# A change to a kernel

A Trainium2 kernel in raw Bass. Each change is traced through the code before it is run; then its result is given, and at the end why.

## The inputs

From the reference program:

~~~python
kernel_name = 'mk_decoder_preln_d1_seqx_r4_2dd530'
~~~

The reference program's inputs, by name, type and shape:

~~~text
x: float32 [16, 128, 512]
ctx_1024: float32 [16, 128, 256]
L0_attn_Wq: float32 [256, 512]
L0_attn_Wk: float32 [256, 512]
L0_attn_Wkg1: float32 [16, 512]
L0_attn_Wkg2: float32 [256, 16]
L0_attn_bkg2: float32 [256]
L0_attn_Wv: float32 [512, 512]
L0_attn_Wg: float32 [512, 512]
L0_attn_bg: float32 [512]
L0_attn_Wo: float32 [512, 512]
L0_xattn_Wq: float32 [512, 512]
L0_xattn_bq: float32 [512]
L0_xattn_Wk: float32 [256, 512]
L0_xattn_bk: float32 [512]
L0_xattn_Wv: float32 [256, 512]
L0_xattn_bv: float32 [512]
L0_xattn_Wkv_dca: float32 [256, 1024]
L0_xattn_bkv_dca: float32 [1024]
L0_xattn_qn_w: float32 [32]
L0_xattn_qn_b: float32 [32]
L0_xattn_kn_w: float32 [32]
L0_xattn_kn_b: float32 [32]
L0_xattn_kn_dca_w: float32 [32]
L0_xattn_kn_dca_b: float32 [32]
L0_xattn_Wo: float32 [512, 512]
L0_xattn_bo: float32 [512]
L0_ffn_Wg: float32 [512, 4]
L0_ffn_bg: float32 [4]
L0_ffn_W1: float32 [4, 512, 2048]
L0_ffn_W2: float32 [4, 2048, 512]
~~~

## The kernel

This version passes the check below. Parts that the changes do not touch are left out, as marked.

~~~python
from contextlib import ExitStack
import concourse.bass as bass
from concourse import mybir
ALU = mybir.AluOpType
ACT = mybir.ActivationFunctionType
AX = mybir.AxisListType
F32 = mybir.dt.float32
F16 = mybir.dt.float16
I32 = mybir.dt.int32
U16 = mybir.dt.uint16
def decoder_layer(nc, stage_out, x, ctx_t, dca_t, w_attn, w_ctx, w_kg2, b_kg2, b_g, b_q, b_kv, b_dca,
                  cols_n, b_o, w_gate, b_gate, w1, w2, out):
    B, L, D = x.shape
    P = 128
    KC = D // P
# ... lines 16 to 49 left out
    with ExitStack() as ctx:
# ... lines 51 to 57 left out
        ident = keep("ident", [P, P])
# ... lines 59 to 84 left out
        head_cols = sb("head_cols", [P, 6])
# ... lines 86 to 140 left out
        qraw = sb("qraw", [P, D])
        qsq = sb("qsq", [P, HEADS, DV + 1])
        qT = sb("qT", [P, KC, L])
# ... lines 144 to 166 left out
        dca32 = flat(qT).rearrange("p (k n) -> p k n", k=CC)
        dca_h = flat(ch).rearrange("p (k n) -> p k n", k=CC)
        dca_l = flat(cl).rearrange("p (k n) -> p k n", k=CC)
        dca_o = [qraw[:, :], flat(pT[2]), flat(kT), vx[1][:, :]]
# ... lines 171 to 253 left out
        psum_all = ctx.enter_context(nc.psum_tensor("ps", [P, 4 * 1024], F32))
# ... lines 255 to 258 left out
        c0, c1 = psum[3][:, 0:512], psum[3][:, 512:1024]
        SCORE_PS = (b1, b0, a0, d0)
        CROSS_PS = (b0, d1, c0, c1)
# ... lines 262 to 288 left out
        qn_r, qT_ps, qT_r = map(sem, ("qn_r", "qT_ps", "qT_r"))
# ... lines 290 to 318 left out
        def after(eng, signal, b, nth=1, per=1, ago=0):
            if not isinstance(b, int) or b >= ago:
                eng.wait_ge(signal, per * (b - ago) + nth)
        def first(b, n):
            return isinstance(b, int) and b == n
        def turn_bank(n):
            return b1 if n >= 5 and n % 2 else a0
        def on(stage, step, *args):
            if stage:
                step(stage, *args)
        def reload_group(b):
            return [g for g, bs in enumerate(RELOADS) if b in bs][0]
        def pipeline(eng, body, drain, first={}):
            def fixed(t):
                return [(t - k, (t - k) % 2, (t - k) // 2) if 0 <= t - k < B else None for k in range(LAGS)]
            for t in range(LAGS):
                if t in first:
                    first[t]()
# ... lines 337 to 351 left out
        CENTRED = {4: 2 * KC + 2, 5: 2 * KC + 4, "kv bias": 2 * KC + 6, 6: 2 * KC + 8, "q bias": 2 * KC + 10}
# ... lines 353 to 368 left out
        consts_b = [(bq_sb[:, :], b_q.partition_broadcast(BROW)), (bo_sb[:, :], b_o.partition_broadcast(P)),
                    (bkv_sb[0:KEYS, :], b_kv.partition_broadcast(KEYS)), (bkv_sb[KEYS:P, :], b_dca.partition_broadcast(NDCA)),
                    (head_cols[:, :], cols_n), *[(wgate_sb[:, k, 0:E], w_gate[:, k * P:(k + 1) * P].rearrange("e p -> p e")) for k in range(KC)],
# ... lines 372 to 400 left out
        def _(sp):
# ... lines 402 to 414 left out
            with nc.allow_non_contiguous_dma(reason="the bias of the decay as a row"):
# ... lines 416 to 531 left out
        def _(pool):
            pool.memset(ident[:, :], 0.0).then_inc(pool_const, 1)
# ... lines 534 to 547 left out
            pool.affine_select(out=ident[:, :], in_=ident[:, :], compare_op=ALU.not_equal, fill=1.0, base=0,
# ... lines 549 to 555 left out
            def deviation(s, n):
                b, par, half = s
                after(pool, stat[n], b, nth=3, per=3)
                pool.tensor_tensor(vare[n][:, :], aggr[n][:, 1:2], eps_row[:, n:n + 1], ALU.add).then_inc(dev[n], 1)
# ... lines 560 to 563 left out
                if n == 0 and first(b, 1):
# ... lines 565 to 575 left out
            def k_decay(s):
# ... lines 577 to 585 left out
                if first(b, 0):
                    centre(4)
                if first(b, 1):
# ... lines 589 to 598 left out
            def k_bias(s):
# ... lines 600 to 602 left out
                if first(b, 0):
                    pool.wait_ge(cent, CENTRED["kv bias"])
                pool.tensor_tensor(kraw[:, :], kraw[:, :], bkv_sb[:, 0:D], ALU.add).then_inc(kb_r, 1)
            def v_bias(s):
# ... lines 607 to 609 left out
                pool.tensor_tensor(vx[par][:, :], vx[par][:, :], bkv_sb[:, D:2 * D], ALU.add).then_inc(vb_r, 1)
            def out_bias(s):
                b, par, half = s
                after(pool, xn2_r, b)
                pool.tensor_tensor(x_all[:, seq(b)], x_all[:, seq(b)], bo_sb[:, :], ALU.add).then_inc(xbo_r, 1)
# ... lines 615 to 730 left out
        def _(act):
            def split_hi(n):
# ... lines 733 to 737 left out
                for src, hi, lo in split_parts(n):
                    last = act.activation(hi, src, ACT.Copy, scale=WS)
                last.then_inc(stage_hi, 1)
            def weights_attention():
                act.wait_ge(consts_a1_in, 16 * len(consts_a1))
                act.activation(wkg1h[:, :, 0:DK], KG_STAGE, ACT.Copy, scale=WS).then_inc(stage_hi, 1)
            def second_hi():
                act.wait_ge(dca_in, 16)
                act.activation(dca_h, dca32, ACT.Copy, scale=XS).then_inc(dca_split, 1)
                split_hi(4)
            def second_out():
                for t in range(4):
                    act.wait_ge(dca_ps, t + 1)
                    act.activation(dca_o[t], psum[2 + t // 2][:, (t % 2) * 512:(t % 2 + 1) * 512], ACT.Copy, scale=UN).then_inc(dca_out, 1)
# ... lines 752 to 754 left out
            def take(dst, ps, scale, done):
                act.activation(dst, ps, ACT.Copy, scale=scale).then_inc(done, 1)
            def cols(ps):
                return ps.rearrange("p (k n) -> p k n", k=KC)
            def x_hi(s):
                after(act, xt_ps, s[0])
                take(xth[:, :, :], cols(a0), XS, xth_r)
                if first(s[0], 0):
                    split_hi(0)
            def kg1_out(s):
                after(act, kg1_ps, s[0])
                if first(s[0], 0):
                    act.wait_ge(pool_const, 5)
                act.activation(kg1[:, :], a1[:, 0:L], ACT.Identity, scale=UN, bias=kg_one[:, :]).then_inc(kg1_r, 1)
                if first(s[0], 0):
                    split_hi(1)
            def log_sigmoid(s):
                b, par, half = s
                after(act, kg2_ps, b)
                act.activation(zl[:, :], a0[:, 0:QK], ACT.Abs).then_inc(lsig, 1)
                after(act, lsig, b, nth=1, per=3)
                act.activation(zl[:, :], zl[:, :], ACT.Exp, scale=-1.0).then_inc(lsig, 1)
                after(act, lsig, b, nth=2, per=3)
                act.activation(zl[:, :], zl[:, :], ACT.Ln, bias=1.0).then_inc(lsig, 1)
                if first(b, 0):
                    split_hi(2)
            def q_decay(s):
                after(act, sums, s[0], nth=3, per=3)
                act.activation(eq[:, :], dq[:, :], ACT.Exp, scale=1.0 / NORM).then_inc(eq_r, 1)
                if first(s[0], 1):
                    second_out()
            def k_decay(s):
                after(act, dk_r, s[0])
                act.activation(dk[:, :, :], dk[:, :, :], ACT.Exp, scale=1.0 / NORM).then_inc(dke_r, 1)
                if first(s[0], 0):
                    split_hi(3)
                if first(s[0], 1):
                    split_hi(6)
            def v_out(s):
                b, par, half = s
                after(act, v_ps, b)
                take(v[par][:, :], a1, UN, v_r)
            def gate_sigmoid(s):
                b, par, half = s
                after(act, gf_r, b, nth=2, per=2)
                act.activation(ge[:, :], ge[:, :], ACT.Exp, scale=-1.0).then_inc(ge_r, 1)
                after(act, ge_r, b, nth=1, per=3)
                act.activation(ge[:, :], ge[:, :], ACT.Ln, bias=1.0).then_inc(ge_r, 1)
                after(act, ge_r, b, nth=2, per=3)
                act.activation(ge[:, :], ge[:, :], ACT.Exp, scale=-1.0).then_inc(ge_r, 1)
                if first(b, 0):
                    split_hi(5)
            def ramp_hi(s):
                if first(s[0], 0):
                    second_hi()
            def row_norm(s, n, dst, done):
                b, par, half = s
                after(act, dev[n], b, nth=3, per=3)
                if n == 2:
                    after(act, x3_st, b, nth=16, per=16, ago=1)
                act.activation(act_pad[:, n:n + 1], rstd[n][:, :], ACT.Copy)
                act.activation(dst[:, :], x_all[:, seq(b)], ACT.Identity, scale=rstd[n][:, :], bias=shift_row[n][:, :]).then_inc(done, 1)
            def o_out(s):
                after(act, oT_ps, s[0])
                take(oT[:, :, :], cols(b0), 1.0, oT_r)
            def o_square(s):
                square(osq[:, :, 1:DV + 1], heads(b1), o_ps, s[0], hq[0])
            def o_hi(s):
                after(act, ot_ps, s[0])
                take(oth[:, :, :], cols(b0), XS, oth_r)
            def ctx_hi(s):
                b, par, half = s
                after(act, ctx_in[par], half, nth=16, per=16)
                after(act, kv_ps, b, nth=2, per=2, ago=1)
                act.activation(cth[:, :, :], ctx32[par][:, :, :], ACT.Copy, scale=XS).then_inc(cth_r, 1)
            def kv_out(s):
                b, par, half = s
                after(act, kv_ps, b, nth=1, per=2)
                take(kraw[0:KEYS, :], c0[0:KEYS], UN, kv_ev)
                after(act, kv_ps, b, nth=2, per=2)
                take(vx[par][0:KEYS, :], c1[0:KEYS], UN, kv_ev)
            def k_square(s):
                square(ksq[:, :, 0:DV], heads(kraw[:, :]), kb_r, s[0], hq[1])
            def k_out(s):
                after(act, kT_ps, s[0])
                act.activation(kT[:, :, 0:KEYS], cols(c0)[:, :, 0:KEYS], ACT.Identity, scale=head_cols[:, 2:3], bias=head_cols[:, 3:4])
                act.activation(kT[:, :, KEYS:L], cols(c0)[:, :, KEYS:L], ACT.Identity, scale=head_cols[:, 4:5], bias=head_cols[:, 5:6]).then_inc(kT_r, 1)
            def x2_hi(s):
                after(act, x2_ps, s[0])
                take(x2h[:, :, :], cols(c0), XS, x2h_r)
                if first(s[0], 0):
                    split_hi(7)
            def q_square(s):
                b, par, half = s
                if isinstance(b, int) and b == 0:
                    act.wait_ge(dca_stored, 64)
                after(act, q_ps, b)
# ... lines 852 to 858 stand in the diff
                half_p = pr[par][:, rnd * 1024:(rnd + 1) * 1024]
                act.activation(half_p, half_p, ACT.Exp, scale=XSCALE).then_inc(exp_r[rnd], 1)
            def p_out(s, r):
                after(act, pT_ps, s[0], nth=r + 1, per=4)
                take(pT[r][:, :, :], cols(d0 if r % 2 else d1), 1.0, pT_r)
            def c_hi(s):
                after(act, pv_ps, s[0])
                take(ch[:, :, :], cols(d1), XS, ch_r)
            def rows_out(n):
                act.wait_ge(x3_ps, n + 1)
                if n >= 2:
                    act.wait_ge(part_ps, n - 1)
                elif n == 1:
                    act.wait_ge(qk_r, B)
                take(rows_T[n % 2], turn_bank(n), 1.0, x3T_r)
            def parts_out(n):
                act.wait_ge(part_ps, n + 1)
                take(lgT[:, :], a1[:, 0:L], 1.0, part_r)
            def body(s):
                on(s[2], k_square)
                on(s[1], ramp_hi)
                on(s[0], row_norm, 0, xn, xn_r)
                on(s[2], q_square)
                on(s[3], p_out, 0)
                on(s[3], p_out, 1)
                on(s[0], x_hi)
                on(s[1], o_out)
                on(s[3], p_out, 2)
                on(s[3], p_out, 3)
                on(s[2], k_out)
# ... lines 889 to 894 stand in the diff
                on(s[0], v_out)
                on(s[0], q_decay)
                on(s[1], o_hi)
                on(s[0], k_decay)
                on(s[3], row_norm, 2, xn3, xn3_r)
                on(s[2], exponents, 1)
                on(s[1], kv_out)
                on(s[1], row_norm, 1, xn2, xn2_r)
                on(s[0], ctx_hi)
                on(s[1], x2_hi)
            def head_deviation(s, n):
                after(act, hv[n], s[0])
                act.activation(hln[n][:, :], hvar[n][:, :], ACT.Ln, bias=0.0).then_inc(hdev[n], 1)
                after(act, hdev[n], s[0], nth=1, per=2)
                act.activation(hrs[n][:, :], hln[n][:, :], ACT.Exp, scale=-0.5).then_inc(hdev[n], 1)
            def drain(p, q, r):
                k_square(q)
                head_deviation(q, 1)
                q_square(q)
                p_out(p, 0)
                head_deviation(q, 2)
                p_out(p, 1)
                o_out(r)
                rows_out(0)
                p_out(p, 2)
                k_out(q)
                p_out(p, 3)
                parts_out(0)
                q_out(q)
                rows_out(1)
                c_hi(p)
                o_square(r)
                head_deviation(r, 0)
                gate_sigmoid(r)
                parts_out(1)
                rows_out(2)
                parts_out(2)
                rows_out(3)
                o_hi(r)
                exponents(q, 0)
                exponents(q, 1)
                parts_out(3)
                kv_out(r)
                row_norm(r, 1, xn2, xn2_r)
                rows_out(4)
                x2_hi(r)
                k_square(r)
                rows_out(5)
                head_deviation(r, 1)
                parts_out(4)
                row_norm(p, 2, xn3, xn3_r)
                q_square(r)
                parts_out(5)
                rows_out(6)
                head_deviation(r, 2)
                k_out(r)
                rows_out(7)
                parts_out(6)
                p_out(q, 0)
                p_out(q, 1)
                q_out(r)
                parts_out(7)
                rows_out(8)
                p_out(q, 2)
                p_out(q, 3)
                c_hi(q)
                exponents(r, 0)
                parts_out(8)
                rows_out(9)
                exponents(r, 1)
                parts_out(9)
                rows_out(10)
                rows_out(11)
                parts_out(10)
                parts_out(11)
                rows_out(12)
                p_out(r, 0)
                p_out(r, 1)
                p_out(r, 2)
                p_out(r, 3)
# ... lines 975 to 988 left out
            def split_piece(e, n):
                _, dst, _, k = w_piece(e, n)
                act.wait_ge(*loaded(e, n))
                act.activation(dst, staging(e, n).rearrange("p (k n) -> p k n", k=k), ACT.Copy, scale=WS).then_inc(w_hi, 1)
            def tokens_hi(e):
                for t in range(4):
                    act.wait_ge(xgT_ps, 4 * e + (t + 1))
                    act.activation(xgh[:, :, t * P:(t + 1) * P], cols(psum[t % 2][:, 0:512]),
                                   ACT.Copy, scale=XS).then_inc(xgh_r, 1)
            def gelu(e, f):
# ... lines 999 to 1002 left out
                act.activation(hg[f % NH], H_PS[f % NH], ACT.Gelu, scale=UN).then_inc(hg_r, 1)
# ... lines 1004 to 1024 left out
        def _(pe):
            def mm3(o, lh, ll, rh, rl, first, last):
                nc.tensor.matmul(o, lh, rh, start=first, stop=False)
                nc.tensor.matmul(o, lh, rl, start=False, stop=False)
                return nc.tensor.matmul(o, ll, rh, start=False, stop=last)
            def turn(ps, src, done):
                for c in range(KC):
                    last = nc.tensor.transpose(ps[:, c * P:(c + 1) * P], src[:, c * P:(c + 1) * P], ident[:, :])
                last.then_inc(done, 1)
            def rows(ps, xh, xl, col, done, opens=True, ks=range(KC)):
                for k in ks:
                    last = mm3(ps, xh[:, k, :], xl[:, k, :], wh[:, k, col:col + D], wl[:, k, col:col + D], opens and k == 0, k == KC - 1)
                if k == KC - 1:
                    last.then_inc(done, 1)
            def second_kv():
                pe.wait_ge(stage_lo, LOWS.index(4) + 2)
                pe.wait_ge(dca_split, 2)
                for t in range(4):
                    ps = psum[2 + t // 2][:, (t % 2) * 512:(t % 2 + 1) * 512]
                    tok = slice((t // 2) * P, (t // 2 + 1) * P)
                    col = slice((t % 2) * D, (t % 2 + 1) * D)
                    for k in range(CC):
                        last = mm3(ps, dca_h[:, k, tok], dca_l[:, k, tok], dca_w[0][k][:, col], dca_w[1][k][:, col], k == 0, k == CC - 1)
# ... lines 1048 to 1051 left out
            def warm(n):
                unit = ident[:, :].bitcast(F16)[:, 0:P]
                for i in range(n):
                    nc.tensor.matmul(c1, unit, unit.unsqueeze(1).to_broadcast([P, 4, P]), start=True, stop=True)
            def a1_turn(s):
# ... lines 1057 to 1061 left out
                turn(a0, xn[:, :], xt_ps)
                if first(b, 0):
                    warm(10)
            def a1_kg1(s):
# ... lines 1066 to 1074 left out
                if first(b, 0):
# ... lines 1076 to 1086 left out
            def a1_kg2(s):
# ... lines 1088 to 1093 left out
                last.then_inc(kg2_ps, 1)
                if first(b, 0):
                    warm(5)
            def a1_v(s):
                b, par, half = s
                weights(b, 0)
                rows(a1, xth, xtl, C_V, v_ps)
                if first(b, 1):
                    second_kv()
            def a1_g(s, ks):
                b, par, half = s
                weights(b, 2)
                after(pe, v_r, b)
                rows(a1, xth, xtl, C_G, g_ps, ks=ks)
            def a2_scores(s):
                b, par, half = s
                after(pe, qk_r, b)
                for c in range(2):
                    for i in reversed(range(NBLK)):
                        for r in range(4):
                            rw = slice(32 * r, 32 * r + 32)
                            w = max(KTW[i], 3 * BLK)
                            o = SCORE_PS[r][0:w, c * 256:(c + 1) * 256].rearrange("p (e t) -> p e t", e=2)[:, :, i * BLK:(i + 1) * BLK]
                            last = nc.tensor.matmul(o, kt[par][rw, c, KTO[i]:KTO[i] + w],
                                                    qeo[par][rw, c * NBLK + i, :, :], start=True, stop=True)
                last.then_inc(sc_ps, 1)
            def a2_o(s):
                b, par, half = s
                after(pe, scm_r, b, nth=MASKS, per=MASKS)
                after(pe, v_r, b)
                sc = scm[:, :].rearrange("p (r c e t) -> p r c e t", r=4, c=2, e=2)
                for h in range(HEADS):
                    j, e = h // 2, h % 2
                    n, c = h % 4, h // 4
                    last = nc.tensor.matmul(b0[n * DV:(n + 1) * DV, c * L:(c + 1) * L], v[par][:, h * DV:(h + 1) * DV],
                                            sc[:, j % 4, j // 4, e, :], start=True, stop=True)
                last.then_inc(oT_ps, 1)
            def a2_o_turn(s):
                after(pe, oT_r, s[0])
                turn(b1, oT[:, :, :].rearrange("p k n -> p (k n)"), o_ps)
            def a2_turn(s):
                after(pe, og_r, s[0])
                if not first(s[0], B - 1):
                    after(pe, shift, s[0], nth=2, per=4, ago=1)
                turn(b0, od[:, :], ot_ps)
            def a2_wo(s):
                b, par, half = s
                weights(b, 3)
                after(pe, otl_r, b)
                rows(b1, oth, otl, C_O, wo_ps)
            def b1_kv(s):
                b, par, half = s
                weights(b, 5)
                if isinstance(b, int) and b == 0:
                    pe.wait_ge(dca_out, 4)
                after(pe, ctl_r, b)
                after(pe, shift, b, nth=4, per=4, ago=1)
                for n, ps in enumerate((c0, c1)):
                    col = slice(n * D, (n + 1) * D)
                    for k in range(CC):
                        last = mm3(ps[0:KEYS, :], cth[:, k, :], ctl[:, k, :], wch[:, k, col], wcl[:, k, col], k == 0, k == CC - 1)
                    last.then_inc(kv_ps, 1)
            def b1_x(s):
                b, par, half = s
                after(pe, xn2_r, b)
                after(pe, kv_ev, b, nth=1, per=2)
                turn(c0, xn2[:, :], x2_ps)
            def b1_q(s):
                b, par, half = s
                weights(b, 6)
                after(pe, kv_ev, b, nth=2, per=2)
                if isinstance(b, int) and b == 0:
                    pe.wait_ge(bq_r, 2)
                nc.tensor.matmul(c1, row_w[:, :], bq16[:, :], start=True, stop=False)
                after(pe, x2l_r, b)
                rows(c1, x2h, x2l, C_XQ, q_ps, False)
            def b1_kT(s):
                after(pe, kn_r, s[0])
                turn(c0, kraw[:, :], kT_ps)
            def b1_qT(s):
                b, par, half = s
                after(pe, qn_r, b)
                after(pe, kT_r, b)
# ... lines 1177 to 1183 stand in the diff
                        rw = slice(32 * r, 32 * r + 32)
                        last = nc.tensor.matmul(CROSS_PS[r][:, c * P:c * P + L], qT[rw, c, :], kT[rw, c, :], start=True, stop=True)
                last.then_inc(xs_ps, 1)
            def b1_scores_round(s, rnd):
                b, par, half = s
# ... lines 1189 to 1195 stand in the diff
                        last = nc.tensor.matmul((c0, c1)[r % 2][:, c * P:c * P + L], qT[rw, c, :], kT[rw, c, :], start=True, stop=True)
                last.then_inc(xs_ps, 1)
            def b2_turn(s, r):
                b, par, half = s
                after(pe, pr_r[r // 2], b)
                if r >= 2:
                    after(pe, pT_r, b, nth=r - 1, per=4)
                elif r == 1:
                    after(pe, x2_r, b, ago=1)
                    if not isinstance(b, int) or b + 2 < B:
                        after(pe, scm_r, b, nth=D0_MASK, per=MASKS, ago=-2)
                else:
                    after(pe, cl_r, b, ago=1)
                ps = d0 if r % 2 else d1
                pg = pr[par][:, :].rearrange("p (m n) -> p m n", n=L)
                for i in range(4):
                    rr, c = 2 * (r // 2) + i % 2, 2 * (r % 2) + i // 2
                    last = nc.tensor.transpose(ps[:, i * L:(i + 1) * L], pg[:, rr * KC + c, :], ident[:, :])
                last.then_inc(pT_ps, 1)
            def b2_pv(s):
                b, par, half = s
                after(pe, pT_r, b, nth=4, per=4)
                after(pe, vb_r, b)
                for h in range(HEADS):
                    c, rr = h // 4, h % 4
                    last = nc.tensor.matmul(d1[32 * rr:32 * rr + 32, c * L:(c + 1) * L], vx[par][:, h * DV:(h + 1) * DV],
                                            pT[2 * (rr // 2) + c // 2][:, 2 * (c % 2) + rr % 2, :], start=True, stop=True)
                last.then_inc(pv_ps, 1)
            def b2_wo(s):
                b, par, half = s
                weights(b, 7)
                after(pe, cl_r, b)
                rows(d0, ch, cl, C_XO, xo_ps)
            def row_turn(n):
                b = ROUTED[n]
                if b < EARLY:
                    g = reload_group(b)
                    pe.wait_ge(x_in[g], 16 * (1 + len(RELOADS[g])))
                else:
                    pe.wait_ge(xn3_r, b + 1)
                if n == 0:
                    pe.wait_ge(scm_r, MASKS * (B - 1) + A0_MASK)
                elif turn_bank(n) is b1 and n == 5:
                    pe.wait_ge(x1_r, B)
                else:
                    pe.wait_ge(x3T_r, n if n < 5 else n - 1)
                turn(turn_bank(n), ring[b % RING] if b < EARLY else xn3[:, :], x3_ps)
            def row_parts(n):
                if n == 0:
                    pe.wait_ge(consts_b_in, 16 * len(consts_b))
                    pe.wait_ge(gf_r, 2 * (B - 1) + 1)
                pe.wait_ge(x3T_r, n + 1)
                x3 = rows_T[n % 2].rearrange("p (k n) -> p k n", k=KC)
                for k in range(KC):
                    last = nc.tensor.matmul(a1[32 * k:32 * k + 32, 0:L], wgate_sb[:, k, :], x3[:, k, :], start=True, stop=True)
                last.then_inc(part_ps, 1)
            def row_logits(n):
                b = ROUTED[n]
                if n == 0:
                    pe.wait_ge(pool_const, 7 + KC)
                pe.wait_ge(part_r, n + 1)
                nc.tensor.matmul(LOGITS[:, b * E:(b + 1) * E], lgT[:, :], sum_e[:, :], start=True, stop=True).then_inc(lg_ps, 1)
            def body(s):
                on(s[1], a2_scores)
                on(s[2], b1_q)
                on(s[3], b2_turn, 0)
                on(s[3], b2_turn, 1)
                on(s[0], a1_turn)
                on(s[1], a2_o)
                on(s[3], b2_turn, 2)
                on(s[3], b2_turn, 3)
                on(s[2], b1_kT)
                on(s[3], b2_pv)
                on(s[0], a1_kg1)
                on(s[1], a2_o_turn)
                on(s[2], b1_qT)
                on(s[0], a1_kg2)
                on(s[2], b1_scores)
                on(s[3], b2_wo)
                on(s[0], a1_v)
# ... lines 1276 to 1278 left out
                if s[1] and first(s[1][0], 0):
# ... lines 1280 to 1285 left out
            def keep_busy(ps, n):
                for i in range(n):
                    nc.tensor.matmul(ps, same_e[:, :, :].rearrange("p e r -> p (e r)"),
# ... lines 1289 to 1408 left out
            def token_turn(e, t):
                if not (isinstance(e, int) and e == 0 and t < 2):
                    pe.wait_ge(xgl_r, 4 * e + (t - 1))
                turn(psum[t % 2][:, 0:512], xg32[:, t, :], xgT_ps)
# ... lines 1413 to 1477 left out
            keep_busy(c1, 26)
            for t in range(4):
                pe.wait_ge(xg_in[t], 16)
                token_turn(0, t)
                keep_busy(c1, 3)
# ... lines 1483 to 1487 left out
        def _(dve):
# ... lines 1489 to 1499 left out
            dve.tensor_scalar(pair_half[:, 0:1], half_id[:, :], -UN / DK, UN, ALU.mult, ALU.add).then_inc(dve_const, 1)
# ... lines 1501 to 1503 left out
            def low(dst, src, scale, hi):
                return dve.scalar_tensor_tensor(dst, src, scale, hi, ALU.mult, ALU.subtract)
            def centre_heads(ap, sums_ap, n):
                dve.tensor_reduce(sums_ap, ap, AX.X, ALU.add).then_inc(cent, 1)
                dve.wait_ge(cent, 2 * n - 1)
                return dve.scalar_tensor_tensor(ap, sums_ap.unsqueeze(len(sums_ap.shape)).to_broadcast(list(sums_ap.shape) + [DV]),
                                                -1.0 / DV, ap, ALU.mult, ALU.add).then_inc(cent, 1)
# ... lines 1511 to 1514 left out
            def means(n):
                dve.wait_ge(stage_in[n % NSTAGE], 16 * (n // NSTAGE + 1))
                for i in range(pieces[n][3]):
                    last = dve.tensor_reduce(cent_mean(n, i), heads(staged(n)[:, i, 0:D]), AX.X, ALU.add)
# ... lines 1519 to 1521 left out
            def split_low(n):
                dve.wait_ge(stage_hi, n + 2)
                for src, hi, lo in split_parts(n):
                    last = low(lo, src, WS, hi)
                last.then_inc(stage_lo, 1)
# ... lines 1527 to 1534 left out
            def bias_kv():
                dve.wait_ge(consts_b_in, 16 * len(consts_b))
                centre_heads(heads(bkv_sb[:, 0:D]), cent_sums[:, 1, :], CENTRED["kv bias"] // 2)
            def bias_q():
                centre_heads(heads(bq_sb[:, :]), cent_sums[0:BROW, 0, :], CENTRED["q bias"] // 2)
                dve.wait_ge(cent, CENTRED["q bias"])
# ... lines 1541 to 1545 left out
            def cols(ps):
                return ps.rearrange("p (k n) -> p k n", k=KC)
# ... lines 1548 to 1558 left out
            def head_var(s, n, sq):
                after(dve, hq[n], s[0])
                dve.tensor_reduce(hvar[n][:, :], sq[:, :, :], AX.X, ALU.add).then_inc(hv[n], 1)
            def head_norm(s, n, dst, src, done, scale=1.0):
                after(dve, hdev[n], s[0], nth=2, per=2)
                dve.scalar_tensor_tensor(heads(dst[:, :]), heads(src), DV ** 0.5 * scale, per_head(hrs[n][:, :]), ALU.mult, ALU.mult).then_inc(done, 1)
            def a1_stats(s):
                b, par, half = s
                if isinstance(b, int):
                    for n in x_loaded(b):
                        dve.wait_ge(x_in[n], 16)
                row_stats(0, x_all[:, seq(b)], b)
                if first(b, 1):
                    second_low()
                if first(b, 0):
                    centre_first()
            def a1_low(s):
                after(dve, xth_r, s[0])
                low(xtl[:, :, :], cols(a0), XS, xth[:, :, :]).then_inc(xtl_r, 1)
                if first(s[0], 0):
                    split_low(0)
                if first(s[0], 1):
                    means(5)
            def a1_weights(s):
                if first(s[0], 0):
                    split_low(1)
            def a1_sums(s):
                b, par, half = s
                after(dve, lsig, b, nth=3, per=3)
                dve.scalar_tensor_tensor(lsg[:, :], a0[:, 0:QK], 0.0, zl[:, :], ALU.min, ALU.subtract).then_inc(sums, 1)
                after(dve, sums, b, nth=1, per=3)
                dve.tensor_tensor_scan(G[:, :], carry[:, :], lsg[:, :], 0.0, ALU.mult, ALU.add).then_inc(sums, 1)
                after(dve, sums, b, nth=2, per=3)
                G3 = G[:, :].rearrange("p (n t) -> p n t", t=BLK)
                m = BLK // 2 - 1
                dve.tensor_tensor(dq[:, :].rearrange("p (n t) -> p n t", t=BLK), G3,
                                  G3[:, :, m:m + 1].to_broadcast([P, 2 * NBLK, BLK]), ALU.subtract).then_inc(sums, 1)
                if first(b, 0):
                    split_low(2)
                    means(4)
                if first(b, 1):
                    means(6)
            def a1_decayed(s):
                b, par, half = s
                after(dve, qk_ps, b)
                after(dve, eq_r, b)
                blocks = lambda ap: ap.rearrange("p (n t) -> p n t", t=BLK)
                for e in range(2):
                    dve.scalar_tensor_tensor(qeo[par][:, :, e, :], blocks(a0[:, 0:QK]), pair_half[:, e:e + 1], blocks(eq[:, :]),
                                             ALU.mult, ALU.mult)
                after(dve, dke_r, b)
                k3 = a0[:, QK:2 * QK].rearrange("p (c t) -> p c t", c=2)
                for i in range(NBLK):
                    w = slice(KTO[i], KTO[i] + KTW[i])
                    last = dve.scalar_tensor_tensor(kt[par][:, :, w], k3[:, :, 0:KTW[i]], GLA_SCALE * UN, dk[:, :, w],
                                                    ALU.mult, ALU.mult)
                last.then_inc(qk_r, 1)
                if first(b, 1):
                    split_low(6)
            def a1_gate(s):
                after(dve, g_ps, s[0])
                dve.scalar_tensor_tensor(gf[:, :], a1, UN, bg_sb[:, :], ALU.mult, ALU.add).then_inc(gf_r, 1)
            def a1_gate_floor(s):
                after(dve, gf_r, s[0], nth=1, per=2)
                dve.tensor_scalar(ge[:, :], gf[:, :], GATE_FLOOR, None, ALU.max).then_inc(gf_r, 1)
                if first(s[0], 0):
                    bias_kv()
            def a2_mask(s, part):
                if part == D0_MASK:
                    wait_apart(sc_ps, s[0] + 1)
                groups = lambda ap: ap.rearrange("p (g t) -> p g t", t=2 * L)
                src, lo, n = {D0_MASK: (d0, 1536, 2), A0_MASK: (a0, 1024, 2), MASKS: (psum[1][:, :], 0, 4)}[part]
                mask = causal[:, :, :].bitcast(I32).rearrange("p e t -> p (e t)").unsqueeze(1).to_broadcast([P, n, 2 * L])
                dve.copy_predicated(groups(scm[:, lo:lo + n * 2 * L]), mask, groups(src)).then_inc(scm_r, 1)
            def a2_norm(s):
                head_norm(s, 0, od, b1, on_r)
            def a2_low(s):
                after(dve, oth_r, s[0])
                low(otl[:, :, :], cols(b0), XS, oth[:, :, :]).then_inc(otl_r, 1)
                if first(s[0], 0):
                    bias_q()
# ... lines 1640 to 1645 stand in the diff
                b, par, half = s
                wait_apart(x1_r, b + 1)
                row_stats(1, x_all[:, seq(b)], b)
            def b1_ctx(s):
                b, par, half = s
                after(dve, cth_r, b)
                low(ctl[:, :, :], ctx32[par][:, :, :], XS, cth[:, :, :]).then_inc(ctl_r, 1)
# ... lines 1653 to 1660 stand in the diff
                after(dve, x2h_r, s[0])
                low(x2l[:, :, :], cols(c0), XS, x2h[:, :, :]).then_inc(x2l_r, 1)
            def b1_q_norm(s):
# ... lines 1664 to 1670 stand in the diff
                dve.wait_ge(xs_ps, 2 * b - EARLY + rnd) if late else after(dve, xs_ps, b)
                s3 = (c0_c1 if rnd or late else b0_d1).rearrange("p (h k) -> p h k", k=L)
                p3 = pr[par][:, rnd * 1024:(rnd + 1) * 1024].rearrange("p (h k) -> p h k", k=L)
                hh8 = slice(rnd * 8, rnd * 8 + 8)
                parts = ((0, slice(0, KEYS), KEYS), (1, slice(KEYS, L), NDCA))
                for n, ks, w in parts:
                    last = dve.tensor_reduce(mx[:, n, hh8], s3[:, :, ks], AX.X, ALU.max)
                last.then_inc(shift, 1)
                after(dve, shift, b, nth=2 * rnd + 1, per=4)
                for n, ks, w in parts:
                    last = dve.tensor_tensor(p3[:, :, ks], s3[:, :, ks], mx[:, n, hh8].unsqueeze(2).to_broadcast([P, 8, w]), ALU.subtract)
                last.then_inc(shift, 1)
            def b1_sums(s, rnd):
                b, par, half = s
                p3 = pr[par][:, rnd * 1024:(rnd + 1) * 1024].rearrange("p (h k) -> p h k", k=L)
                hh8 = slice(rnd * 8, rnd * 8 + 8)
                after(dve, exp_r[rnd], b)
                for n, ks in ((0, slice(0, KEYS)), (1, slice(KEYS, L))):
                    last = dve.tensor_reduce(sm[:, n, hh8], p3[:, :, ks], AX.X, ALU.add)
                last.then_inc(norm[rnd], 1)
                after(dve, norm[rnd], b, nth=1, per=2)
                dve.reciprocal(rc[:, :, hh8], sm[:, :, hh8]).then_inc(norm[rnd], 1)
            def b2_low(s):
                after(dve, ch_r, s[0])
                low(cl[:, :, :], cols(d1), XS, ch[:, :, :]).then_inc(cl_r, 1)
            def b2_residual(s):
                b, par, half = s
                after(dve, xo_ps, b)
                after(dve, xbo_r, b)
                dve.scalar_tensor_tensor(x_all[:, seq(b)], d0, UN, x_all[:, seq(b)], ALU.mult, ALU.add).then_inc(x2_r, 1)
            def b2_stats(s):
                b, par, half = s
                wait_apart(x2_r, b + 1)
                row_stats(2, x_all[:, seq(b)], b)
            def body(s):
                on(s[2], b1_low)
                on(s[0], a1_stats)
                on(s[2], head_var, 1, ksq)
                on(s[1], a2_mask, D0_MASK)
                on(s[1], a2_mask, A0_MASK)
                on(s[1], a2_mask, MASKS)
                on(s[2], head_var, 2, qsq)
                on(s[2], b1_k_norm)
                on(s[1], a1_gate)
                on(s[0], a1_low)
                on(s[1], a1_gate_floor)
                on(s[2], b1_q_norm)
                on(s[3], b2_low)
                on(s[2], b1_q_out)
                on(s[1], head_var, 0, osq)
                on(s[1], b1_ctx)
                on(s[0], a1_weights)
                on(s[2], b1_softmax, 0)
                on(s[1], a2_norm)
                on(s[3], b2_residual)
                on(s[3], b2_stats)
                on(s[0], a1_sums)
                on(s[1], a2_low)
                on(s[2], b1_softmax, 1)
                on(s[1], a2_residual)
                on(s[1], b1_stats)
                on(s[2], b1_sums, 0)
                on(s[0], a1_decayed)
                on(s[2], b1_sums, 1)
            cents = [2 * (KC + len(POOL_CENTRED) + 2)]
            def chained(ins):
                cents[0] += 1
                ins.then_inc(cent, 1)
                dve.wait_ge(cent, cents[0])
            def refined(s, n):
                after(dve, hdev[n], s[0], nth=2, per=2)
                chained(dve.scalar_tensor_tensor(newton[n][:, :], hvar[n][:, :], 0.0, hrs[n][:, :], ALU.add, ALU.mult))
                chained(dve.scalar_tensor_tensor(newton[n][:, :], newton[n][:, :], -0.5, hrs[n][:, :], ALU.mult, ALU.mult))
                chained(dve.scalar_tensor_tensor(hrs[n][:, :], newton[n][:, :], 1.5, hrs[n][:, :], ALU.add, ALU.mult))
            def last_probs(s):
                b, par, half = s
                after(dve, norm[1], b, nth=2, per=2)
                p3 = pr[par][:, 1024:2048].rearrange("p (h k) -> p h k", k=L)
                for n, ks, w in ((0, slice(0, KEYS), KEYS), (1, slice(KEYS, L), NDCA)):
                    last = dve.tensor_tensor(p3[:, :, ks], p3[:, :, ks], rc[:, n, 8:16].unsqueeze(2).to_broadcast([P, 8, w]), ALU.mult)
# ... lines 1751 to 1807 left out
            link(dve.tensor_tensor(lg, LOGITS.rearrange("p (b e) -> p b e", e=E), bgate_sb[:, :].unsqueeze(1).to_broadcast([P, B, E]), ALU.add))
# ... lines 1809 to 1815 left out
            link(dve.tensor_tensor(flat(cmp_gt), flat(cmp_gt), flat(cmp_eq), ALU.add))
            link(dve.tensor_reduce(rank[:, :, :], cmp_gt[:, :, :, :], AX.X, ALU.add))
# ... lines 1818 to 1821 left out
            link(dve.tensor_reduce(l2[:, :], ohl[:, :, :], AX.X, ALU.add))
# ... lines 1823 to 1825 left out
            link(dve.tensor_scalar(den[:, :], ed[:, :], 1.0, None, ALU.add))
# ... lines 1827 to 1831 left out
            link(dve.tensor_tensor(score[:, :, :], score[:, :, :], sc2[:, :, :], ALU.add))
# ... lines 1833 to 1852 left out
            def candidates(n):
                part, shift_by, R = ROUNDS[n]
                return dve.scalar_tensor_tensor(cand[n % 2][:, 0:R, :], step_id[:, 0:R, :], float(2 ** shift_by),
                                                thr_half[:, part, :].unsqueeze(1).to_broadcast([P, R, E]), ALU.mult, ALU.add)
# ... lines 1857 to 1894 left out
            link(dve.tensor_tensor_scan(flat4(running), flat4(restart), total, 0.0, ALU.mult, ALU.add))
            all_gt = running[:, 0, :, B - 1]
            link(dve.tensor_tensor(flat4(place), flat4(running), total, ALU.subtract))
            link(dve.tensor_tensor(flat4(place), flat4(place), within, ALU.add))
            dve.tensor_scalar(ties[:, :], all_gt, -1.0, float(CAP), ALU.mult, ALU.add)
            dve.tensor_tensor(slot1[:, :], slot0[:, :], all_gt, ALU.add)
            link(dve.tensor_tensor(pos_gt[:, :, :], place[:, 0], per_e(slot0[:, :]), ALU.add))
            link(dve.tensor_tensor(take[:, :, :], place[:, 1], per_e(ties[:, :]), ALU.is_le))
            dve.tensor_tensor(take[:, :, :], take[:, :, :], picked[:, 1], ALU.mult)
            link(dve.tensor_tensor(pos_eq[:, :, :], place[:, 1], per_e(slot1[:, :]), ALU.add))
            dve.tensor_tensor(pos_gt[:, :, :], pos_gt[:, :, :], picked[:, 0], ALU.mult)
            link(dve.tensor_tensor(pos_eq[:, :, :], pos_eq[:, :, :], take[:, :, :], ALU.mult))
            link(dve.scalar_tensor_tensor(posT[:, :, :], pos_gt[:, :, :], FAR, pos_eq[:, :, :], ALU.add, ALU.add))
# ... lines 1908 to 1934 left out
            def token_slots():
                link(dve.tensor_scalar(taken[:, :, :], rank[:, :, :], 2.0, None, ALU.is_lt))
                link(dve.tensor_copy(upto[:, :, 0], taken[:, :, 0]))
                for e in range(1, E):
                    link(dve.tensor_tensor(upto[:, :, e], upto[:, :, e - 1], taken[:, :, e], ALU.add))
                for k in range(2):
                    link(dve.scalar_tensor_tensor(by_id[k][:, :, :], upto[:, :, :], float(k + 1), taken[:, :, :], ALU.is_equal, ALU.mult))
                for k in range(2):
                    link(dve.tensor_tensor(sel_k[:, :, :], by_id[k][:, :, :], posT[:, :, :].rearrange("p e b -> p b e"), ALU.mult))
                    link(dve.tensor_reduce(idx[:, k, :], sel_k[:, :, :], AX.X, ALU.add))
# ... lines 1945 to 1947 left out
            def token_weights():
                for k in range(2):
                    link(dve.tensor_tensor(sel_k[:, :, :], by_id[k][:, :, :], score[:, :, :], ALU.mult))
                    link(dve.tensor_reduce(w_raw[:, k, :], sel_k[:, :, :], AX.X, ALU.add))
# ... lines 1952 to 1958 left out
            def tokens_low(e):
                for t in range(4):
                    dve.wait_ge(xgh_r, 4 * e + (t + 1))
                    tk = slice(t * P, (t + 1) * P)
                    low(xgl[:, :, tk], cols(psum[t % 2][:, 0:512]), XS, xgh[:, :, tk]).then_inc(xgl_r, 1)
# ... lines 1964 to 1973 left out
            def last_results():
# ... lines 1975 to 1977 left out
                for t in range(CAP // P):
# ... lines 1979 to 1982 left out
                    dve.scalar_tensor_tensor(y_sb[:, t, :], psum[2 + t // 2][:, (t % 2) * 512:(t % 2 + 1) * 512], slot_w[:, t:t + 1],
                                             xg32[:, t, :], ALU.mult, ALU.add).then_inc(y_ev, 1)
# ... lines 1985 to 2022 left out
            def combine(k, b):
# ... lines 2024 to 2026 left out
                dve.scalar_tensor_tensor(x_all[:, b * D:(b + 1) * D], yg[b], wk[:, k, b:b + 1],
                                         x_all[:, b * D:(b + 1) * D], ALU.mult, ALU.add).then_inc(comb, 1)
# ... lines 2029 to 2072 left out
~~~

## The check

Each version is built for the chip and then run in the instruction-level simulator with its race detector on. The run must end, and the outputs must be finite and agree with the reference within bounds. A version can fail by a data race, a semaphore race, a deadlock, NaN or inf, wrong values, a read of memory that it has not written, or a refusal by the build. The simulator fills memory that was never written with NaN and refuses most reads of bytes that still belong to an earlier tile.

## Change 1, to the kernel above

~~~diff
--- before.py
+++ after.py
@@ -852,7 +852,10 @@
                 act.activation(qsq[:, :, 0:DV], heads(c1), ACT.Square, scale=UN).then_inc(hq[2], 1)
             def q_out(s):
                 after(act, qT_ps, s[0])
-                act.activation(qT[:, :, :], cols(c0), ACT.Identity, scale=head_cols[:, 0:1], bias=head_cols[:, 1:2]).then_inc(qT_r, 1)
+                act.activation(qT[:, :, :], cols(c0), ACT.Identity, scale=head_cols[:, 0:1], bias=head_cols[:, 1:2]).then_inc(qT_r, 2)
+            def q_out_half(s):
+                after(act, qT_ps, s[0])
+                act.activation(qT[:, 2:4, :], cols(c0)[:, 2:4, :], ACT.Identity, scale=head_cols[:, 0:1], bias=head_cols[:, 1:2]).then_inc(qT_r, 1)
             def exponents(s, rnd):
                 b, par, half = s
                 after(act, shift, b, nth=2 * rnd + 2, per=4)
@@ -889,6 +892,7 @@
                 on(s[3], c_hi)
                 on(s[0], kg1_out)
                 on(s[1], o_square)
+                on(s[2], q_out_half)
                 on(s[0], log_sigmoid)
                 on(s[1], gate_sigmoid)
                 on(s[2], exponents, 0)
@@ -1177,7 +1181,7 @@
                 turn(c0, qraw[:, :], qT_ps)
             def b1_scores(s):
                 b, par, half = s
-                after(pe, qT_r, b)
+                after(pe, qT_r, b, nth=2, per=2)
                 after(pe, cl_r, b, ago=1)
                 for c in range(KC):
                     for r in range(4):
@@ -1189,7 +1193,7 @@
                 if rnd:
                     after(pe, shift, b, nth=2, per=4)
                 else:
-                    after(pe, qT_r, b)
+                    after(pe, qT_r, b, nth=2, per=2)
                 for c in range(KC):
                     for r in (2 * rnd, 2 * rnd + 1):
                         rw = slice(32 * r, 32 * r + 32)
@@ -1640,6 +1644,8 @@
                     split_low(5)
             def a2_residual(s):
                 b, par, half = s
+                if first(b, 1):
+                    split_low(7)
                 after(dve, wo_ps, b)
                 dve.scalar_tensor_tensor(x_all[:, seq(b)], b1, UN, x_all[:, seq(b)], ALU.mult, ALU.add).then_inc(x1_r, 1)
             def b1_stats(s):
@@ -1653,8 +1659,6 @@
                 if first(b, 0):
                     split_low(4)
                     split_low(3)
-                if first(b, 1):
-                    split_low(7)
             def b1_k_norm(s):
                 head_norm(s, 1, kraw, kraw[:, :], kn_r)
             def b1_low(s):
@@ -1664,7 +1668,7 @@
                 head_norm(s, 2, qraw, c1, qn_r, UN)
             def b1_q_out(s):
                 after(dve, qT_ps, s[0])
-                dve.tensor_scalar(qT[:, :, :], cols(c0), head_cols[:, 0:1], head_cols[:, 1:2], ALU.mult, ALU.add).then_inc(qT_r, 1)
+                dve.tensor_scalar(qT[:, 0:2, :], cols(c0)[:, 0:2, :], head_cols[:, 0:1], head_cols[:, 1:2], ALU.mult, ALU.add).then_inc(qT_r, 1)
             def b1_softmax(s, rnd):
                 b, par, half = s
                 late = isinstance(b, int) and b > EARLY
~~~

### Trace

1. The hunks, in order.
   - ACT `q_out`: `qT_r` now rises by 2. New `q_out_half` reads `cols(c0)[:, 2:4, :]`, writes `qT[:, 2:4, :]`, adds 1.
   - ACT `body`: `on(s[2], q_out_half)` between `o_square` and `log_sigmoid`.
   - PE `b1_scores` and `b1_scores_round`: waits on `qT_r` become `nth=2, per=2`.
   - DVE `a2_residual` gains `split_low(7)` at b=1; `b1_ctx` loses it.
   - DVE `b1_q_out`: chunks 0:2 of `c0` and `qT` only, adding 1.

2. Do the `qT_r` counts agree? A steady b gets 1 from ACT and 1 from DVE; a drained one gets 2 from `q_out`. PE waits for 2b+2: 2 at b=0, 4 at b=1. In the last trips `q_out(q)` and `q_out(r)` each supply 2. The DVE drain is left out; in the old arrangement `q_out` alone supplied the drained sequences.

3. Could the wait be met by one engine twice? A second ACT increment needs `qT_ps` at b+2, which PE gives in `b1_qT` of b+1, after `b1_scores` of b has already waited for 2b+2. Both engines' increments are therefore needed, and no early increment can stand in.

4. Does the new ACT position make a cycle? PE's order is `a1_kg1`, `a2_o_turn`, `b1_qT`, `a1_kg2`, `b1_scores`. ACT runs `kg1_out`, `o_square`, `q_out_half`, `log_sigmoid`. The half needs `qT_ps`; that needs `qn_r` and `kT_r`. `k_out` precedes it on ACT, and DVE's `b1_q_norm` precedes `b1_q_out`. `kg2_ps`, wanted by `log_sigmoid`, follows `b1_qT`. No cycle in these lines.

5. Bytes of `qT`. The halves are disjoint in chunk index. Is the `dca32` alias still being read when ACT writes at b=0, trip t=2? `second_kv` waits `dca_split` for 2 at t=1, before PE's later `qT_ps`. DVE's `second_low` body is left out; its name and that count of 2 are all that is printed. The previous sequence's `qT` reads by PE precede the `qT_ps` of the next, and matmuls complete in order.

6. Operands: `head_cols[:, 0:1]` and `[:, 1:2]` as scale and bias on ACT are the columns `q_out` already used, and `k_out` reads others of the same tile earlier in the ACT body. Both `[P, 2, 128]` shapes match on input and output. ACT and DVE may both read PSUM.

7. `split_low(7)` moves later within t=2 (s[1] holds b=1). It waits `stage_hi` for 9; `split_hi(7)` is in `x2_hi` at b=0, trip t=1. `split_low(6)` was at t=1 in `a1_decayed`, so 7 still follows 6. No other `split_low` fires between the two positions at t=2. Its user, `weights(b, 7)` in `b2_wo`, first runs at t=3 (s[3], b=0). The body of `weights` and LOWS are left out, but the order of increments is unchanged.

8. Do the two halves read one PSUM bank at once? `c0 = psum[3][:, 0:512]` is 512 fp32, 2 KiB, exactly one bank. DVE reads columns 0:256 on all 128 partitions; ACT reads columns 256:512 on all 128. Both start from the same event: `after(dve, qT_ps, s[0])` and `after(act, qT_ps, s[0])`. Neither waits on the other's `qT_r`; PE alone does. Disjoint columns do not help: the Trainium skill's PSUM page states that ScalarE and VectorE accesses to one bank and quadrant collide, two reads included, even at disjoint columns.

9. Is some other line between them? Before DVE's half stand `b1_q_norm` and `b2_low`, the latter waiting on `ch_r` from ACT's `c_hi`. That orders DVE after `c_hi`, not after `q_out_half`. On ACT, `o_square` waits on PE's `o_ps`, not on this DVE read. Elsewhere the pattern is serial: `a1_low` waits `xth_r` before rereading `a0`, and `b1_low` waits `x2h_r` before rereading `c0`. The pair stays unordered at b=0 and in every steady trip.

10. Weighing: counts, cycle, aliases and the moved split close on the printed lines. What remains is the unordered pair of `c0` reads by ACT and DVE. It can occur first at t=2 for b=0, and a detector that counts bank conflicts should report it. The remaining doubt is whether two reads are counted. Forecast: a PSUM bank conflict.

Verdict before the run: it fails with a data race (chance of passing: 33 in 100).

### Result

The version failed with a data race.

~~~text
PsumBankConflict: PSUM bank conflict (core 0): Activation READ(ps) and the earlier DVE READ(ps) both use PSUM bank 6, partitions 0-31, and nothing orders them: the earlier instruction is DVE instruction #110 and engine Activation is only synchronized with DVE instructions through #109.
Prior Instruction I-6185 : DVE TensorScalarPtr wait:S[qT_ps]>=1 out=[dt.float32@qT_set:[[512, 128], [1, 256]]] in=[dt.float32@ps_set+3072:[[4096, 128], [1, 256]], dt.float32@head_cols_set:[[6, 128], [1, 1]], dt.float32@head_cols_set+1:[[6, 128], [1, 1]]] op0=AluOpType.mult reverse0=False op1=AluOpType.add reverse1=False apply_transpose=False is_tensor_scalar_addr=False is_scalar_tensor_tensor=False is_tensor_tensor_scan=False negate_second_output=False  update:S[qT_r]++1
Current Instruction I-1211 : ACT Activation wait:S[qT_ps]>=1 out=[dt.float32@qT_set+256:[[512, 128], [1, 256]]] in=[dt.float32@ps_set+3328:[[4096, 128], [1, 256]], dt.float32@head_cols_set+1:[[6, 128], [1, 1]], dt.float32@head_cols_set:[[6, 128], [1, 1]], 0] func=ActivationFunctionType.Identity  update:S[qT_r]++1
~~~

## Trying a fix

Steps 8 and 9 found this: DVE I-6185 (#110) is `b1_q_out` at `ps_set+3072`, ACT I-1211 is `q_out_half` at +3328, both bank 6 of `c0`. ACT is synchronized through #109 only, so it must wait for DVE's `qT_r` increment, 2b+1.

~~~diff
--- before.py
+++ after.py
@@ -855,4 +855,5 @@
                 act.activation(qT[:, :, :], cols(c0), ACT.Identity, scale=head_cols[:, 0:1], bias=head_cols[:, 1:2]).then_inc(qT_r, 2)
             def q_out_half(s):
+                after(act, qT_r, s[0], nth=1, per=2)
                 after(act, qT_ps, s[0])
                 act.activation(qT[:, 2:4, :], cols(c0)[:, 2:4, :], ACT.Identity, scale=head_cols[:, 0:1], bias=head_cols[:, 1:2]).then_inc(qT_r, 1)
~~~

Only DVE can raise `qT_r` from 2b to 2b+1, so the ACT read follows the DVE read, and ACT's own increment follows the wait. Already `qT_ps` requires DVE to pass `b1_q_norm`; only `b2_low` stands between, and its `ch_r` comes from the earlier `c_hi`, so no cycle appears. PE still sees 2b+2. The remaining risk is a second fault, likely around the moved `split_low(7)` or the left-out drains. Chance of passing: 87 in 100.

The patched version passed the check.

The run confirms that waiting for `qT_r` at 2b+1 orders the ACT read after the DVE read and closes no cycle; the patched version was not run on a chip. This cures the fault. It gives up the overlap of the two halves, while the division of `qT` between the engines stays. The forecast's remark on the drains and the moved `split_low(7)` rested partly on left-out lines; no second fault appeared.

## Why change 1 failed

The deciding rule is in the message and in the Trainium skill's PSUM page: ScalarE and VectorE reads of one bank and quadrant collide even at disjoint columns, which mostly gives the readers wrong data and ends the run with status 1004. Before the change, `c0` had one reader of the transposed query per sequence, DVE in steady trips and ACT in `q_out`, so no such pair existed. On trn2 hardware the reads would collide whenever they overlap in time; no chip run is shown.

The trace in hindsight. The forecast was right. Step 8 decided it: one bank, two readers, one releasing event. Step 9 is loose at the reported trip: "the latter waiting on `ch_r`" cannot apply at b=0, t=2, because s[3] would be sequence -1 and `b2_low` does not run. There `b1_q_out` directly follows `b1_q_norm`, which agrees with #109 and #110; the finding stands. The open doubt of step 10, "whether two reads are counted", is settled: the message names READ against READ. Steps 2, 5 and 7 leaned on left-out lines (DVE drain, `second_low` and `weights`), so step 10 claims too much where it says that counts, aliases and the moved split "close on the printed lines"; the moved `split_low(7)` and the `qT_r` counts stand unchanged in the patched version. The recount in step 7 holds: `stage_hi` reaches 1 + 8 = 9.

To carry over. When the evacuation of a PSUM tile is split between ScalarE and VectorE, check that the halves lie in different banks (or different quadrants) or that the one access is ordered after the other, by a wait or a chain of waits; disjoint columns, and both accesses being reads, do not make it safe.
